# A change to a kernel

A Trainium2 kernel in raw Bass for eight cores. Each change is traced through the code before it is run; then its result is given, and at the end why.

## The inputs

The reference program's inputs, by name, type and shape, before any split over the cores:

~~~text
x: float32 [16, 128, 1024]
ctx_4096: float32 [16, 128, 1024]
L0_xattn_Wq: float32 [1024, 1024]
L0_xattn_bq: float32 [1024]
L0_xattn_Wk: float32 [1024, 256]
L0_xattn_bk: float32 [256]
L0_xattn_Wv: float32 [1024, 256]
L0_xattn_bv: float32 [256]
L0_xattn_Wo: float32 [1024, 1024]
L0_xattn_bo: float32 [1024]
L0_ffn_kernel: bool [1024, 1024]
L0_ffn_scale: float32 []
~~~

## The kernel

This version passes the check below. Parts that the changes do not touch are left out, as marked.

~~~python
import concourse.bass as bass
from concourse import mybir
F32 = mybir.dt.float32
F32R = mybir.dt.float32r
F16 = mybir.dt.float16
ALU = mybir.AluOpType
ACT = mybir.ActivationFunctionType
AX = mybir.AxisListType.X
N_CORES = 8
N_BATCH = 16
NB = N_BATCH // N_CORES
P = 128
D = 1024
KC = D // P
TOK = NB * P
HD = 32
NKV = 8
G = 4
U4 = P // HD
J = NKV // U4
KV = NKV * HD
HI, LO = 0, 1
TERMS = ((HI, HI), (HI, LO), (LO, HI))
EPS = 1e-5
SOFTMAX_SCALE = float(HD) ** -0.5
P_EXC = 0.8
N_EXC = round(D * P_EXC)
INHIBIT = -4.0
FFN_UP = 256.0
HALF = D // 2
KVX = TOK + 2 * KV
AHEAD = 3
RAW = 6
PR = 4
N_COLS = J * G + J + KV + 1
KB = 1024
WQ_PAIRS = KC // 2
KVX_CUT = TOK + KV
C_BK, C_BV, C_SCALE = J * G, J * G + J, J * G + J + KV
WQ0_AFTER = (6, 7, 7, 7)
def raw_order():
    order = []
    for k in range(KC):
        order += [("kvx", k, 0, KVX_CUT), ("kvx", k, KVX_CUT, KVX)] if k == 0 else [("kvx", k, 0, KVX)]
        order += [("wq", 0, pair) for pair in range(WQ_PAIRS) if WQ0_AFTER[pair] == k]
    order += [("wq", 1, pair) for pair in range(WQ_PAIRS)] + [("wo", k) for k in range(KC)]
    return order
RAW_CHUNKS = raw_order()
C_WQ1 = RAW_CHUNKS.index(("wq", 1, 0))
C_WO = RAW_CHUNKS.index(("wo", 0))
GROUPS = tuple((b, j) for j in range(J) for b in range(NB))
UNITS = tuple((b, j, g) for b, j in GROUPS for g in range(G))
N_UNIT = len(UNITS)
FFN_COLS = (((0, HALF), (HALF, D)), ((0, HALF), (HALF, D - P), (D - P, D)))
FFN_FIRST = (0, len(FFN_COLS[0]))
N_WARM = 24
SP_STEPS = (
    ("load_x", 0), ("load_raw", 0), ("load_raw", 1), ("load_raw", 2), ("load_raw", 3), ("load_raw", 4),
    ("load_raw", 5), ("load_x", 1), ("load_raw", 6), ("load_raw", 7), ("load_raw", 9), ("load_cols",),
    ("load_raw", 8), ("load_raw", 10), ("load_raw", 11), ("load_raw", 12), ("load_raw", 13), ("load_raw", 14),
    ("load_raw", 15), ("load_raw", 16), ("load_raw", 17), ("load_raw", 18), ("load_bo",), ("load_raw", 19),
    ("load_raw", 20), ("load_raw", 21), ("load_raw", 22), ("load_raw", 23), ("load_raw", 24), ("load_x2", 0),
    ("load_x2", 1), ("store", 0, 0), ("store", 0, 1), ("store", 1, 0), ("store", 1, 1), ("store", 1, 2),)
POOL_STEPS = (
    ("inv_std", 0), ("split_lo", 4, 0, 1), ("split_lo", 5, 0, 1), ("inv_std", 1), ("split_lo", 9, 0, 1),
    ("split_lo", 8, 0, 2), ("scale_consts",), ("split_lo", 12, 1, 2), ("split_lo", 13, 0, 2),
    ("split_lo", 14, 0, 1), ("split_lo", 15, 1, 2), ("split_lo", 16, 0, 1), ("normalise", 0),
    ("split_lo", 18, 0, 2), ("normalise", 1), ("split_lo", 18, 1, 2), ("normalise", 2), ("normalise", 3),
    ("normalise", 4), ("normalise", 5), ("split_lo", 17, 1, 2), ("normalise", 6), ("split_lo", 19, 1, 2),
    ("load_ffn",), ("normalise", 7), ("normalise", 8), ("split_lo", 20, 0, 2), ("normalise", 9),
    ("normalise", 10), ("split_lo", 20, 1, 2), ("split_lo", 21, 0, 2), ("normalise", 11), ("normalise", 12),
    ("normalise", 13), ("split_lo", 23, 1, 2), ("normalise", 14), ("normalise", 15), ("split_lo", 24, 0, 2),
    ("add_bo", 0), ("split_lo", 24, 1, 2), ("add_bo", 1), ("inv_std", 2), ("inv_std", 3),)
ACT_STEPS = (
    ("split_hi", 0), ("split_hi", 1), ("split_hi", 2), ("split_hi", 3), ("split_hi", 4), ("split_hi", 5),
    ("split_hi", 6), ("split_hi", 7), ("xt_out", 0), ("split_hi", 9), ("split_hi", 8), ("xt_out", 1),
    ("split_hi", 10), ("k_out", 0), ("split_hi", 12), ("split_hi", 11), ("k_out", 1), ("split_hi", 13),
    ("split_hi", 14), ("split_hi", 15), ("q_out", 0, 0), ("q_out", 0, 1), ("split_hi", 16), ("q_out", 0, 2),
    ("split_hi", 17), ("q_out", 0, 3), ("split_hi", 18), ("exps", 0), ("exps", 1), ("q_out", 1, 0), ("exps", 2),
    ("q_out", 1, 1), ("split_hi", 20), ("exps", 3), ("exps", 4), ("exps", 5), ("exps", 6), ("split_hi", 19),
    ("q_out", 1, 2), ("exps", 7), ("y_out", 0), ("exps", 8), ("q_out", 1, 3), ("split_hi", 21), ("pt_out", 5),
    ("exps", 9), ("exps", 10), ("exps", 11), ("exps", 12), ("y_out", 1), ("split_hi", 24), ("exps", 13),
    ("exps", 14), ("split_hi", 22), ("split_hi", 23), ("y_out", 2), ("exps", 15), ("pt_out", 14),
    ("pt_out", 15), ("y_out", 3), ("x2t_out", 0), ("x2t_out", 1),)
DVE_STEPS = (
    ("x_stats", 0), ("split_lo", 0, 0, 1), ("split_lo", 1, 0, 1), ("split_lo", 2, 0, 1), ("x_norm", 0),
    ("split_lo", 3, 0, 1), ("x_stats", 1), ("split_lo", 6, 0, 1), ("split_lo", 7, 0, 1), ("x_norm", 1),
    ("xt_out", 0), ("xt_out", 1), ("split_lo", 8, 1, 2), ("split_lo", 10, 1, 2), ("split_lo", 10, 0, 2),
    ("k_copy", 0), ("split_lo", 11, 0, 2), ("split_lo", 12, 0, 2), ("split_lo", 11, 1, 2),
    ("split_lo", 13, 1, 2), ("k_out", 0), ("q_out", 0, 0), ("k_out", 1), ("q_out", 0, 1),
    ("split_lo", 15, 0, 2), ("v_out", 0), ("q_out", 0, 2), ("row_max", 0), ("v_out", 1), ("q_out", 0, 3),
    ("row_max", 1), ("row_max", 2), ("recip", 0), ("q_out", 1, 0), ("k_copy", 1), ("recip", 1), ("row_max", 3),
    ("q_out", 1, 1), ("pt_out", 0), ("recip", 2), ("row_max", 4), ("row_max", 5), ("recip", 3), ("row_max", 6),
    ("pt_out", 1), ("recip", 4), ("pt_out", 2), ("recip", 5), ("split_lo", 17, 0, 2), ("pt_out", 3),
    ("recip", 6), ("row_max", 7), ("pt_out", 4), ("row_max", 8), ("recip", 7), ("q_out", 1, 2), ("y_out", 0),
    ("split_lo", 19, 0, 2), ("q_out", 1, 3), ("recip", 8), ("row_max", 9), ("row_max", 10), ("pt_out", 6),
    ("row_max", 11), ("recip", 9), ("pt_out", 7), ("recip", 10), ("row_max", 12), ("row_max", 13),
    ("recip", 11), ("pt_out", 8), ("recip", 12), ("row_max", 14), ("pt_out", 9), ("y_out", 1), ("pt_out", 10),
    ("recip", 13), ("split_lo", 21, 1, 2), ("pt_out", 11), ("row_max", 15), ("recip", 14),
    ("split_lo", 22, 1, 2), ("split_lo", 22, 0, 2), ("pt_out", 12), ("y_out", 2), ("recip", 15),
    ("split_lo", 23, 0, 2), ("pt_out", 13), ("x2_out", 0, 0), ("y_out", 3), ("x2_out", 0, 1), ("x2_stats", 0),
    ("x2_norm", 0), ("x2t_out", 0), ("x2_out", 1, 0), ("x2_out", 1, 1), ("x2_stats", 1), ("ffn_out", 0, 0),
    ("x2_norm", 1), ("x2t_out", 1), ("ffn_out", 0, 1), ("ffn_out", 1, 0), ("ffn_out", 1, 1), ("ffn_out", 1, 2),)
PE_STEPS = (
    ("kv_chunk", 0), ("kv_chunk", 1), ("transpose_x", 0), ("kv_chunk", 2), ("kv_chunk", 3), ("kv_chunk", 4),
    ("kv_chunk", 5), ("kv_chunk", 6), ("transpose_x", 1), ("kv_chunk", 7), ("q_steps", 0, 0, 0, 1),
    ("q_steps", 0, 2, 0, 1), ("q_steps", 0, 1, 0, 1), ("q_steps", 0, 0, 1, 2), ("q_steps", 0, 2, 1, 2),
    ("q_steps", 0, 3, 0, 1), ("q_steps", 0, 2, 2, 3), ("q_steps", 0, 0, 2, 3), ("q_steps", 0, 3, 1, 2),
    ("q_steps", 0, 2, 3, 4), ("q_steps", 0, 1, 1, 2), ("q_steps", 0, 3, 2, 3), ("q_steps", 0, 1, 2, 3),
# ... lines 110 to 132 left out
def nth(table, *step):
    at = table.index(step)
    return sum(other[0] == step[0] for other in table[:at + 1])
PT_BY_ACT = tuple(step[1] for step in ACT_STEPS if step[0] == "pt_out")
def wait(engine, semaphore, count):
    if count > 0:
        engine.wait_ge(semaphore, count)
def attention_ffn(nc, kvx, x, wq, cols, wo, bo, ffn_w, out):
    base = (nc.sbuf_base + 31) // 32 * 32
    R_KVX = base
    R_WQ0 = R_KVX + KC * 2 * KVX * 4
    R_WQ1 = R_WQ0 + 32 * KB
    R_XT = R_WQ1 + 32 * KB
    R_QY = R_XT + 16 * KB
    R_KPK = R_QY + 16 * KB
    R_X = R_KPK + 16 * KB
    R_PT = R_X + 8 * KB
    R_RAW = R_PT + 8 * KB
    R_END = R_RAW + RAW * 4 * KB
    def at(name, shape, dtype, offset):
        return nc.alloc_sbuf_tensor_at(name, shape, dtype, offset=offset)
    cursor = [R_END]
    def const(name, shape, dtype):
        size = 4
        for s in shape[1:]:
            size *= s
        t = at(name, shape, dtype, cursor[0])
        cursor[0] += (size + 31) // 32 * 32
        return t
# ... lines 162 to 164 left out
    qy = at("qy", [P, J, G, 2, TOK], F32R, R_QY)
    kpk = [at(f"kpk{j}", [P, NB, 2, 2, 2, P], F32R, R_KPK + j * 8 * KB) for j in range(J)]
# ... lines 167 to 171 left out
    WO_A = 5
# ... lines 173 to 180 left out
    ident = const("ident", [P, P], F32)
    cols_s = const("cols_s", [P, N_COLS], F32)
# ... lines 183 to 187 left out
    ve = const("ve", [P, 1], F32)
    rstd = [const(f"rstd{i}", [P, 1], F32) for i in range(2)]
    bq_d = const("bq_d", [P, J * G], F32)
    rstd_q = [const(f"rstd_q{i}", [P, 1], F32) for i in range(2)]
    rstd_inh = [const(f"rstd_inh{i}", [P, 1], F32) for i in range(2)]
    nb = [const(f"nb{i}", [P, U4], F32) for i in range(AHEAD)]
    sums = [const(f"sums{i}", [P, U4], F32) for i in range(2)]
    rsum = [const(f"rsum{i}", [P, U4], F32) for i in range(2)]
    assert cursor[0] <= nc.sbuf_usable_end, (cursor[0], nc.sbuf_usable_end)
    bank = [nc.alloc_psum_tensor(f"bank{i}", [P, HALF], F32) for i in range(8)]
    k_bank, v_bank, x_t = bank[0:2], bank[2:4], bank[6:8]
    q_bank = [bank[4:8], [bank[4], bank[5], bank[4], bank[5]]]
    score, prob_t, y_bank = bank[0:3], [bank[3], bank[6]], bank[7]
# ... lines 201 to 203 left out
    def sem(name):
        return nc.alloc_semaphore(name)
    kvx_loaded = [sem(f"kvx_loaded{i}") for i in range(KC + 1)]
    raw_loaded = [sem(f"raw_loaded{i}") for i in range(RAW)]
    x_loaded = [sem(f"x_loaded{b}") for b in range(NB)]
    x2_loaded = [sem(f"x2_loaded{b}") for b in range(NB)]
    out_stored = [sem(f"out_stored{b}") for b in range(NB)]
    const_loaded, bo_loaded, ffn_loaded = sem("const_loaded"), sem("bo_loaded"), sem("ffn_loaded")
    const_made, k_zeroed = sem("const_made"), sem("k_zeroed")
    raw_hi, raw_lo_dve, raw_lo_pool = sem("raw_hi"), sem("raw_lo_dve"), sem("raw_lo_pool")
    kv_done, k_hi, k_ready, v_ready = sem("kv_done"), sem("k_hi"), sem("k_ready"), sem("v_ready")
    k_low = sem("k_low")
    ln_stat, ln_var, ln_ve, ln_rstd, ln_scale = (
        sem("ln_stat"), sem("ln_var"), sem("ln_ve"), sem("ln_rstd"), sem("ln_scale"))
    xn_ready, xt_done, xt_hi, xt_ready = sem("xn_ready"), sem("xt_done"), sem("xt_hi"), sem("xt_ready")
    q_done, q_hi, q_ready = sem("q_done"), sem("q_hi"), sem("q_ready")
    qk_done, neg_max_ready = sem("qk_done"), sem("neg_max_ready")
    exp_done, rsum_ready, prob_ready = sem("exp_done"), sem("rsum_ready"), sem("prob_ready")
    tp_done, pv_done = sem("tp_done"), sem("pv_done")
    pt_ready_dve, pt_ready_act = sem("pt_ready_dve"), sem("pt_ready_act")
    y_hi, y_ready = sem("y_hi"), sem("y_ready")
    xbo_ready, o_done, x2_ready = sem("xbo_ready"), sem("o_done"), sem("x2_ready")
    xn2_ready, x2t_done, x2t_hi, x2t_ready = (
        sem("xn2_ready"), sem("x2t_done"), sem("x2t_hi"), sem("x2t_ready"))
    ffn_done, out_ready = sem("ffn_done"), sem("out_ready")
    N_CONST_MADE = 6
    def raw_part(i, part):
        chunk = RAW_CHUNKS[i]
        if chunk[0] == "kvx":
            _, k, c0, c1 = chunk
            return kvx_s[:, k, part, c0:c1], kvx_raw[k][:, c0:c1]
        slot = raw[slot_use(i) % RAW]
        if chunk[0] == "wq":
            _, j, pair = chunk
            return wq_s[j][:, pair, part, :, :].rearrange("p k c -> p (k c)"), slot[:, :]
        return wo_part(chunk[1], part), slot[:, :]
    def slot_use(i):
        return sum(c[0] != "kvx" for c in RAW_CHUNKS[:i])
    def kvx_count(i):
        return sum(c[0] == "kvx" for c in RAW_CHUNKS[:i])
    def slot_chunk(u):
        return [i for i, c in enumerate(RAW_CHUNKS) if c[0] != "kvx"][u]
    def wo_part(k, part):
        return wo_a[:, k, part, :] if k < WO_A else wo_b[:, k - WO_A, part, :]
    def lo_count(table, i, part):
        pieces = [step for step in table if step[0] == "split_lo"]
        return max((n + 1 for n, (_, chunk, h, halves) in enumerate(pieces)
                    if chunk == i and (part is None or halves == 1 or h == part)), default=0)
    def wait_split(engine, *chunks, part=None):
        wait(engine, raw_lo_pool, max(lo_count(POOL_STEPS, i, part) for i in chunks))
        wait(engine, raw_lo_dve, max(lo_count(DVE_STEPS, i, part) for i in chunks))
    def wait_pt(engine, units):
        by_act = sum(n < units for n in PT_BY_ACT)
        wait(engine, pt_ready_dve, units - by_act)
        wait(engine, pt_ready_act, by_act)
    def half(tile):
        return slice(tile * 2 * HD, (tile + 1) * 2 * HD), slice((1 - tile) * 2 * HD, (2 - tile) * 2 * HD)
    def k_block(u, j, part):
        return kpk[j][u * HD:(u + 1) * HD, :, u // 2, part, u % 2, :]
    def q_count(j, g):
        return j * G + g + 1
    block = nc.Block()
    with block:
        @block.sync
        def _(sp):
            def load_x(b):
                sp.dma_start(x_raw[b][:, :], x[b * P:(b + 1) * P, :]).then_inc(x_loaded[b], 16)
            def load_cols():
                sp.dma_start(cols_s[:, :], cols).then_inc(const_loaded, 16)
            def load_raw(i):
                if RAW_CHUNKS[i][0] == "kvx":
                    _, k, c0, c1 = RAW_CHUNKS[i]
                    sp.dma_start(kvx_raw[k][:, c0:c1], kvx[k, :, c0:c1]).then_inc(kvx_loaded[kvx_count(i)], 16)
                else:
                    u = slot_use(i)
                    if u >= RAW:
                        wait_split(sp, slot_chunk(u - RAW))
                    src = wq[RAW_CHUNKS[i][1], RAW_CHUNKS[i][2]] if i < C_WO else wo[RAW_CHUNKS[i][1]]
                    sp.dma_start(raw[u % RAW][:, :], src).then_inc(raw_loaded[u % RAW], 16)
            def load_bo():
                sp.wait_ge(q_done, G)
                sp.dma_start(bo_s[:, :], bo.partition_broadcast(P)).then_inc(bo_loaded, 16)
            def load_x2(b):
                sp.wait_ge(q_done, J * G)
                sp.dma_start(x2[b][:, :], x[b * P:(b + 1) * P, :]).then_inc(x2_loaded[b], 16)
            def store(b, i):
                c0, c1 = FFN_COLS[b][i]
                sp.wait_ge(out_ready, FFN_FIRST[b] + i + 1)
                sp.dma_start(out[b * P:(b + 1) * P, c0:c1], x2[b][:, c0:c1]).then_inc(out_stored[b], 16)
            for step, *i in SP_STEPS:
                if step == "load_x":
                    load_x(*i)
                elif step == "load_cols":
                    load_cols()
                elif step == "load_raw":
                    load_raw(*i)
                elif step == "load_bo":
                    load_bo()
                elif step == "load_x2":
                    load_x2(*i)
                elif step == "store":
                    store(*i)
            for b in range(NB):
                sp.wait_ge(out_stored[b], len(FFN_COLS[b]) * 16)
        @block.gpsimd
        def _(pool):
            pool.memset(ident[:, :], 0.0).then_inc(const_made, 1)
            pool.memset(minus_half[:, :], -0.5).then_inc(const_made, 1)
            pool.memset(eps_s[:, :], EPS).then_inc(const_made, 1)
            pool.wait_ge(const_made, 3)
            pool.affine_select(out=ident[:, :], in_=ident[:, :], compare_op=ALU.not_equal, fill=1.0,
                               base=0, pattern=[[-1, P]], channel_multiplier=1).then_inc(const_made, 1)
            for j in range(J):
                pool.memset(kpk[j][:, :, :, :, :, :].rearrange("p b t h s k -> p (b t h s k)").bitcast(F32),
                            0.0).then_inc(k_zeroed, 1)
            def inv_std(i):
                b = i % NB
                pool.wait_ge(ln_var, i + 1)
                pool.tensor_tensor(ve[:, :], mv[b][:, 1:2], eps_s[:, :], ALU.add).then_inc(ln_ve, 1)
                pool.wait_ge(ln_ve, i + 1)
                pool.tensor_tensor(rstd[b][:, :], ve[:, :], minus_half[:, :], ALU.pow).then_inc(ln_rstd, 1)
                pool.wait_ge(ln_rstd, i + 1)
                pool.tensor_scalar((rstd_q if i < NB else rstd_inh)[b][:, :], rstd[b][:, :],
                                   SOFTMAX_SCALE if i < NB else INHIBIT, None, ALU.mult).then_inc(ln_scale, 1)
            def split_lo(i, h, halves):
                lo, whole = raw_part(i, LO)
                hi, _ = raw_part(i, HI)
                width = whole.shape[1] // halves
                cols = slice(h * width, (h + 1) * width)
                pool.wait_ge(raw_hi, nth(ACT_STEPS, "split_hi", i))
                pool.tensor_tensor(lo[:, cols], whole[:, cols], hi[:, cols].bitcast(F32),
                                   ALU.subtract).then_inc(raw_lo_pool, 1)
            def scale_consts():
                pool.wait_ge(const_loaded, 16)
                pool.tensor_scalar(scale_d[:, :], cols_s[:, C_SCALE:C_SCALE + 1], 1.0 / FFN_UP, None,
                                   ALU.mult).then_inc(const_made, 1)
                pool.tensor_scalar(bq_d[:, :], cols_s[:, 0:J * G], SOFTMAX_SCALE, None,
                                   ALU.mult).then_inc(const_made, 1)
            def normalise(n):
                pool.wait_ge(rsum_ready, n + 1)
                pool.tensor_tensor(pr[n % PR][:, :, :], pr[n % PR][:, :, :],
                                   rsum[n % 2][:, :].unsqueeze(2).broadcast_to([P, U4, P]),
                                   ALU.mult).then_inc(prob_ready, 1)
            def add_bo(b):
                pool.wait_ge(bo_loaded, 16)
                pool.wait_ge(x2_loaded[b], 16)
                pool.tensor_tensor(x2[b][:, :], x2[b][:, :], bo_s[:, :], ALU.add).then_inc(xbo_ready, 1)
            def load_ffn():
                pool.wait_ge(q_done, J * G)
                pool.dma_start(ffn_s[:, :, :], ffn_w.rearrange("(k p) n -> p k n", p=P)).then_inc(ffn_loaded, 16)
            for step, *i in POOL_STEPS:
                if step == "split_lo":
                    split_lo(*i)
                elif step == "inv_std":
                    inv_std(*i)
                elif step == "scale_consts":
                    scale_consts()
                elif step == "normalise":
                    normalise(*i)
                elif step == "load_ffn":
                    load_ffn()
                elif step == "add_bo":
                    add_bo(*i)
        @block.scalar
        def _(act):
            def split_hi(i):
                if RAW_CHUNKS[i][0] == "kvx":
                    act.wait_ge(kvx_loaded[kvx_count(i)], 16)
                else:
                    u = slot_use(i)
                    act.wait_ge(raw_loaded[u % RAW], 16 * (u // RAW + 1))
                if i == C_WQ1:
                    wait_split(act, *[c for c in range(C_WQ1) if RAW_CHUNKS[c][0] == "kvx"])
                if i == C_WO:
                    act.wait_ge(kv_done, J + NB)
                if i == C_WO + WO_A:
                    act.wait_ge(q_done, G)
                hi, whole = raw_part(i, HI)
                act.activation(hi, whole, ACT.Copy).then_inc(raw_hi, 1)
            def xt_out(b):
                for r in range(2):
                    act.wait_ge(xt_done, 2 * b + r + 1)
                    act.activation(xt[:, 4 * r:4 * r + 4, HI, b * P:(b + 1) * P],
                                   x_t[r][:, :].rearrange("p (k t) -> p k t", k=4), ACT.Copy).then_inc(xt_hi, 1)
            def k_out(j):
                act.wait_ge(kv_done, j + 1)
                act.wait_ge(k_zeroed, j + 1)
                act.wait_ge(const_loaded, 16)
                for u in range(U4):
                    rows = slice(u * HD, (u + 1) * HD)
                    act.activation(k_block(u, j, HI), k_bank[j][rows, 0:TOK].rearrange("p (b k) -> p b k", b=NB),
                                   ACT.Identity, bias=cols_s[rows, C_BK + j:C_BK + j + 1]).then_inc(k_hi, 1)
            def q_out(j, g):
                act.wait_ge(q_done, q_count(j, g))
                act.wait_ge(const_made, N_CONST_MADE)
                m = j * G + g
                act.activation(qy[:, j, g, :, :], q_bank[j][g][:, 0:TOK].unsqueeze(1).broadcast_to([P, 2, TOK]),
                               ACT.Identity, bias=bq_d[:, m:m + 1]).then_inc(q_hi, 1)
            def exps(n):
                act.wait_ge(neg_max_ready, n + 1)
                wait(act, tp_done, n - PR + 1)
                wait(act, rsum_ready, n - 1)
                for u in range(U4):
                    last = act.activation(pr[n % PR][:, u, :], score[n % AHEAD][:, u * P:(u + 1) * P], ACT.Exp,
                                          bias=nb[n % AHEAD][:, u:u + 1],
                                          accum_out=sums[n % 2][:, u:u + 1])
                last.then_inc(exp_done, 1)
            def y_out(grp):
                b, j = GROUPS[grp]
                act.wait_ge(pv_done, grp + 1)
                act.activation(qy[:, j, :, HI, b * P:(b + 1) * P],
                               y_bank[:, :].rearrange("p (g q) -> p g q", g=G), ACT.Copy).then_inc(y_hi, 1)
            def pt_out(n):
                act.wait_ge(tp_done, n + 1)
                wait(act, pv_done, n // G - 1)
                act.activation(pt[n // G % 2][:, :, n % G, :], prob_t[n % 2][:, :].rearrange("p (u q) -> p u q", u=U4),
                               ACT.Copy).then_inc(pt_ready_act, 1)
            def x2t_out(b):
                for r in range(2):
                    act.wait_ge(x2t_done, 2 * b + r + 1)
                    act.activation(xnt[b][:, HI, 4 * r:4 * r + 4, :],
                                   x2t_bank[b][r][:, :].rearrange("p (k t) -> p k t", k=4), ACT.Copy,
                                   scale=FFN_UP).then_inc(x2t_hi, 1)
# ... lines 427 to 444 left out
        def _(dve):
            def split_lo(i, h, halves):
                lo, whole = raw_part(i, LO)
                hi, _ = raw_part(i, HI)
                width = whole.shape[1] // halves
                cols = slice(h * width, (h + 1) * width)
                dve.wait_ge(raw_hi, nth(ACT_STEPS, "split_hi", i))
                dve.tensor_tensor(lo[:, cols], whole[:, cols], hi[:, cols].bitcast(F32),
                                  ALU.subtract).then_inc(raw_lo_dve, 1)
            def ln_stats(i, src, h):
                if h == 0:
                    wait(dve, ln_var, i)
                dve.bn_stats(st[:, h, :], src[:, h * HALF:(h + 1) * HALF]).then_inc(ln_stat, 1)
            def ln_aggregate(i):
                dve.wait_ge(ln_stat, 2 * i + 2)
                dve.bn_aggr(mv[i % NB][:, :], st[:, :, :].rearrange("p a b -> p (a b)")).then_inc(ln_var, 1)
            def x_stats(b):
                dve.wait_ge(x_loaded[b], 16)
                for h in range(2):
                    ln_stats(b, x_raw[b], h)
                ln_aggregate(b)
            def x_norm(b):
                dve.wait_ge(ln_scale, b + 1)
                dve.tensor_scalar(x_raw[b][:, :], x_raw[b][:, :], mv[b][:, 0:1], rstd_q[b][:, 0:1],
                                  ALU.subtract, ALU.mult).then_inc(xn_ready, 1)
            def xt_out(b):
                for r in range(2):
                    dve.wait_ge(xt_hi, 2 * b + r + 1)
                    dst = xt[:, 4 * r:4 * r + 4, :, b * P:(b + 1) * P]
                    dve.tensor_tensor(dst[:, :, LO, :], x_t[r][:, :].rearrange("p (k t) -> p k t", k=4),
                                      dst[:, :, HI, :].bitcast(F32), ALU.subtract).then_inc(xt_ready, 1)
            def k_out(j):
                dve.wait_ge(const_loaded, 16)
                for u in range(U4):
                    rows = slice(u * HD, (u + 1) * HD)
                    dve.wait_ge(k_hi, U4 * j + u + 1)
                    dve.scalar_tensor_tensor(
                        out=k_block(u, j, LO), in0=k_bank[j][rows, 0:TOK].rearrange("p (b k) -> p b k", b=NB),
                        scalar=cols_s[rows, C_BK + j:C_BK + j + 1], in1=k_block(u, j, HI).bitcast(F32),
                        op0=ALU.add, op1=ALU.subtract).then_inc(k_low, 1)
            def k_copy(j):
                dve.wait_ge(k_hi, U4 * (j + 1))
                for tile in range(2):
                    own, other = half(tile)
                    last = dve.tensor_copy(
                        kpk[j][other, :, tile, HI, :, :].rearrange("p b s k -> p b (s k)"),
                        kpk[j][own, :, tile, HI, :, :].rearrange("p b s k -> p b (s k)"))
                last.then_inc(k_ready, 1)
            def v_out(b):
                dve.wait_ge(const_loaded, 16)
                dve.wait_ge(kv_done, J + b + 1)
                dve.tensor_tensor(v_s[:, b, :], v_bank[b][:, 0:KV], cols_s[:, C_BV:C_BV + KV],
                                  ALU.add).then_inc(v_ready, 1)
            def q_out(j, g):
                dve.wait_ge(q_hi, q_count(j, g))
                m = j * G + g
                for tile in range(2):
                    own, other = half(tile)
                    last = dve.scalar_tensor_tensor(
                        out=qy[other, j, g, tile, :], in0=q_bank[j][g][own, 0:TOK], scalar=bq_d[own, m:m + 1],
                        in1=qy[own, j, g, tile, :].bitcast(F32), op0=ALU.add, op1=ALU.subtract)
                last.then_inc(q_ready, 1)
            def row_max(n):
                dve.wait_ge(qk_done, n + 1)
                dve.tensor_reduce(nb[n % AHEAD][:, :], score[n % AHEAD][:, :].rearrange("p (u k) -> p u k", u=U4),
                                  AX, ALU.max, negate=True).then_inc(neg_max_ready, 1)
            def recip(n):
                dve.wait_ge(exp_done, n + 1)
                wait(dve, prob_ready, n - 1)
                dve.reciprocal(rsum[n % 2][:, :], sums[n % 2][:, :]).then_inc(rsum_ready, 1)
            def pt_out(n):
                dve.wait_ge(tp_done, n + 1)
                wait(dve, pv_done, n // G - 1)
                dve.tensor_copy(pt[n // G % 2][:, :, n % G, :],
                                prob_t[n % 2][:, :].rearrange("p (u q) -> p u q", u=U4)).then_inc(pt_ready_dve, 1)
            def y_out(grp):
                b, j = GROUPS[grp]
                dve.wait_ge(y_hi, grp + 1)
                dst = qy[:, j, :, :, b * P:(b + 1) * P]
                dve.tensor_tensor(dst[:, :, LO, :], y_bank[:, :].rearrange("p (g q) -> p g q", g=G),
                                  dst[:, :, HI, :].bitcast(F32), ALU.subtract).then_inc(y_ready, 1)
            def x2_out(b, h):
                dve.wait_ge(o_done, 2 * b + h + 1)
                dve.wait_ge(xbo_ready, b + 1)
                cols = slice(h * HALF, (h + 1) * HALF)
                dve.tensor_tensor(x2[b][:, cols], o_bank[b][h][:, :], x2[b][:, cols],
                                  ALU.add).then_inc(x2_ready, 1)
                dve.wait_ge(x2_ready, 2 * b + h + 1)
                ln_stats(NB + b, x2[b], h)
            def x2_stats(b):
                ln_aggregate(NB + b)
            def x2_norm(b):
                dve.wait_ge(ln_scale, NB + b + 1)
                dve.tensor_scalar(xn2[b][:, 0:N_EXC], x2[b][:, 0:N_EXC], mv[b][:, 0:1], rstd[b][:, 0:1],
                                  ALU.subtract, ALU.mult)
                dve.tensor_scalar(xn2[b][:, N_EXC:D], x2[b][:, N_EXC:D], mv[b][:, 0:1], rstd_inh[b][:, 0:1],
                                  ALU.subtract, ALU.mult).then_inc(xn2_ready, 1)
            def x2t_out(b):
                for r in range(2):
                    dve.wait_ge(x2t_hi, 2 * b + r + 1)
                    dve.scalar_tensor_tensor(
                        out=xnt[b][:, LO, 4 * r:4 * r + 4, :],
                        in0=x2t_bank[b][r][:, :].rearrange("p (k t) -> p k t", k=4), scalar=FFN_UP,
                        in1=xnt[b][:, HI, 4 * r:4 * r + 4, :],
                        op0=ALU.mult, op1=ALU.subtract).then_inc(x2t_ready, 1)
            def ffn_out(b, i):
                dve.wait_ge(ffn_done, FFN_FIRST[b] + i + 1)
                c0, c1 = FFN_COLS[b][i]
                cols = slice(c0, c1)
                dve.scalar_tensor_tensor(out=x2[b][:, cols], in0=ffn_bank[b][i][:, 0:c1 - c0], scalar=scale_d[:, 0:1],
                                         in1=x2[b][:, cols], op0=ALU.mult, op1=ALU.add).then_inc(out_ready, 1)
            for step, *i in DVE_STEPS:
                if step == "split_lo":
# ... lines 558 to 564 left out
                elif step == "k_out":
                    k_out(*i)
                elif step == "v_out":
                    v_out(*i)
                elif step == "q_out":
                    q_out(*i)
                elif step == "k_copy":
                    k_copy(*i)
                elif step == "row_max":
                    row_max(*i)
                elif step == "recip":
                    recip(*i)
                elif step == "pt_out":
                    pt_out(*i)
# ... lines 579 to 586 left out
                elif step == "x2t_out":
                    x2t_out(*i)
                elif step == "ffn_out":
                    ffn_out(*i)
        @block.tensor
        def _(pe):
            def kv_chunk(k):
                wait_split(pe, RAW_CHUNKS.index(("kvx", k, 0, KVX if k else KVX_CUT)))
                for j in range(J):
                    for w_part, c_part in TERMS:
                        last = pe.matmul(k_bank[j][:, 0:TOK],
                                         kvx_s[:, k, w_part, TOK + j * P:TOK + (j + 1) * P],
                                         kvx_s[:, k, c_part, 0:TOK],
                                         start=k == 0 and (w_part, c_part) == TERMS[0],
                                         stop=k == KC - 1 and (w_part, c_part) == TERMS[-1])
                    if k == KC - 1:
                        last.then_inc(kv_done, 1)
                if k == 0:
                    wait_split(pe, RAW_CHUNKS.index(("kvx", k, KVX_CUT, KVX)))
                for b in range(NB):
                    for c_part, w_part in TERMS:
                        last = pe.matmul(v_bank[b][:, 0:KV], kvx_s[:, k, c_part, b * P:(b + 1) * P],
                                         kvx_s[:, k, w_part, TOK + KV:TOK + 2 * KV],
                                         start=k == 0 and (c_part, w_part) == TERMS[0],
                                         stop=k == KC - 1 and (c_part, w_part) == TERMS[-1])
                    if k == KC - 1:
                        last.then_inc(kv_done, 1)
            def transpose_x(b):
                pe.wait_ge(xn_ready, b + 1)
                for r in range(2):
                    wait(pe, xt_ready, 2 * (b - 1) + r + 1)
                    for k in range(4):
                        c = 4 * r + k
                        last = pe.transpose(x_t[r][:, k * P:(k + 1) * P], x_raw[b][:, c * P:(c + 1) * P],
                                            ident[:, :])
                    last.then_inc(xt_done, 1)
            def q_steps(j, g, k0, k1):
                for k in range(k0, k1):
                    if k == 0 and j == 0:
                        pe.wait_ge(xt_ready, 2 * NB)
                    if k == 0 and j == 1:
                        pe.wait_ge(q_ready, q_count(0, g) if g < 2 else q_count(1, g - 2))
                    wait_split(pe, RAW_CHUNKS.index(("wq", j, k // 2)), part=k % 2)
                    for w_part, x_part in TERMS:
                        last = pe.matmul(q_bank[j][g][:, 0:TOK],
                                         wq_s[j][:, k // 2, w_part, k % 2, g * P:(g + 1) * P], xt[:, k, x_part, :],
                                         start=k == 0 and (w_part, x_part) == TERMS[0],
                                         stop=k == KC - 1 and (w_part, x_part) == TERMS[-1])
                    if k == KC - 1:
                        last.then_inc(q_done, 1)
            def scores(n):
                b, j, g = UNITS[n]
                pe.wait_ge(q_ready, q_count(j, g))
                if (b, g) == (0, 0):
                    pe.wait_ge(k_low, U4 * (j + 1))
                    pe.wait_ge(k_ready, j + 1)
                if n == 1:
                    pe.wait_ge(k_low, U4 * J)
                if n == 2:
                    pe.wait_ge(v_ready, 1)
                wait(pe, exp_done, n - AHEAD + 1)
                for tile in range(2):
                    for k_p in (HI, LO):
                        last = pe.matmul(score[n % AHEAD][:, tile * 2 * P:(tile + 1) * 2 * P],
                                         qy[:, j, g, tile, b * P:(b + 1) * P],
                                         kpk[j][:, b, tile, k_p, :, :].rearrange("p s k -> p (s k)"),
                                         start=k_p == HI, stop=k_p == LO)
                last.then_inc(qk_done, 1)
            def transpose_p(n):
                pe.wait_ge(prob_ready, n + 1)
                if n == 0:
                    pe.wait_ge(v_ready, NB)
                if n == 1:
                    pe.wait_ge(q_ready, q_count(0, 2))
                wait_pt(pe, n - 1)
                for u in range(U4):
                    last = pe.transpose(prob_t[n % 2][:, u * P:(u + 1) * P], pr[n % PR][:, u, :], ident[:, :])
                last.then_inc(tp_done, 1)
            def attend(grp):
                b, j = GROUPS[grp]
                wait_pt(pe, G * (grp + 1))
                if grp == 0:
                    pe.wait_ge(q_ready, q_count(0, 3))
                wait(pe, y_ready, grp)
                for u in range(U4):
                    head = j * U4 + u
                    last = pe.matmul(y_bank[u * HD:(u + 1) * HD, :], v_s[:, b, head * HD:(head + 1) * HD],
                                     pt[grp % 2][:, u, :, :].rearrange("p g q -> p (g q)"), start=True, stop=True)
                last.then_inc(pv_done, 1)
# ... lines 676 to 693 left out
            def transpose_x2(b):
                pe.wait_ge(xn2_ready, b + 1)
                if b == 0:
                    wait_pt(pe, N_UNIT)
                    pe.wait_ge(exp_done, N_UNIT)
                for r in range(2):
                    for k in range(4):
                        c = 4 * r + k
                        last = pe.transpose(x2t_bank[b][r][:, k * P:(k + 1) * P],
                                            xn2[b][:, c * P:(c + 1) * P], ident[:, :])
                    last.then_inc(x2t_done, 1)
            def ffn(b, s0, s1):
                for s in range(s0, s1):
# ... lines 707 to 716 left out
                    for part in (HI, LO):
                        last = pe.matmul(ffn_bank[b][i][:, 0:c1 - c0], xnt[b][:, part, k, :], ffn_s[:, k, c0:c1],
                                         start=k == 0 and part == HI, stop=k == KC - 1 and part == LO)
                    if k == KC - 1:
                        last.then_inc(ffn_done, 1)
            pe.wait_ge(const_made, 4)
            for _ in range(N_WARM):
                pe.transpose(x_t[1][:, 0:P], ident[:, :], ident[:, :])
            for step, *i in PE_STEPS:
                if step == "kv_chunk":
                    kv_chunk(*i)
                elif step == "transpose_x":
                    transpose_x(*i)
                elif step == "q_steps":
# ... lines 731 to 743 left out
def kernel(x, ctx_4096, L0_xattn_Wq, L0_xattn_bq, L0_xattn_Wk, L0_xattn_bk, L0_xattn_Wv, L0_xattn_bv,
# ... lines 745 to 771 left out
    args = [nc.dram_tensor(n, a.shape, mybir.dt.from_np(a.dtype), kind="ExternalInput").ap()
            for n, a in in_maps[0].items()]
    out = nc.dram_tensor("out", (TOK, D), F32, kind="ExternalOutput").ap()
# ... lines 775 to 778 left out
~~~

## The check

Each version is built for the chip and then run in the instruction-level simulator with its race detector on. The run must end, and the outputs must be finite and agree with the reference within bounds. A version can fail by a data race, a semaphore race, a deadlock, NaN or inf, wrong values, a read of memory that it has not written, or a refusal by the build. The simulator fills memory that was never written with NaN and refuses most reads of bytes that still belong to an earlier tile.

## Change 1, to the kernel above

~~~diff
--- before.py
+++ after.py
@@ -53,13 +53,15 @@
 N_UNIT = len(UNITS)
 FFN_COLS = (((0, HALF), (HALF, D)), ((0, HALF), (HALF, D - P), (D - P, D)))
 FFN_FIRST = (0, len(FFN_COLS[0]))
-N_WARM = 24
+N_WARM = 16
+N_FILL = 28
 SP_STEPS = (
-    ("load_x", 0), ("load_raw", 0), ("load_raw", 1), ("load_raw", 2), ("load_raw", 3), ("load_raw", 4),
-    ("load_raw", 5), ("load_x", 1), ("load_raw", 6), ("load_raw", 7), ("load_raw", 9), ("load_cols",),
+    ("load_raw", 0), ("load_raw", 1), ("load_raw", 2), ("load_x", 0), ("load_raw", 3), ("load_raw", 4),
+    ("load_x", 1), ("load_raw", 5), ("load_raw", 6), ("load_raw", 7), ("load_raw", 9), ("load_cols",),
     ("load_raw", 8), ("load_raw", 10), ("load_raw", 11), ("load_raw", 12), ("load_raw", 13), ("load_raw", 14),
-    ("load_raw", 15), ("load_raw", 16), ("load_raw", 17), ("load_raw", 18), ("load_bo",), ("load_raw", 19),
-    ("load_raw", 20), ("load_raw", 21), ("load_raw", 22), ("load_raw", 23), ("load_raw", 24), ("load_x2", 0),
+    ("spread_k", 0), ("spread_k", 1), ("load_raw", 15), ("load_raw", 16), ("load_raw", 17), ("load_raw", 18),
+    ("load_bo",), ("load_raw", 19), ("load_raw", 20), ("load_raw", 21), ("load_raw", 22), ("load_raw", 23),
+    ("load_raw", 24), ("move_q", 0), ("move_q", 1), ("move_q", 2), ("move_q", 3), ("load_x2", 0),
     ("load_x2", 1), ("store", 0, 0), ("store", 0, 1), ("store", 1, 0), ("store", 1, 1), ("store", 1, 2),)
 POOL_STEPS = (
     ("inv_std", 0), ("split_lo", 4, 0, 1), ("split_lo", 5, 0, 1), ("inv_std", 1), ("split_lo", 9, 0, 1),
@@ -86,21 +88,21 @@
     ("x_stats", 0), ("split_lo", 0, 0, 1), ("split_lo", 1, 0, 1), ("split_lo", 2, 0, 1), ("x_norm", 0),
     ("split_lo", 3, 0, 1), ("x_stats", 1), ("split_lo", 6, 0, 1), ("split_lo", 7, 0, 1), ("x_norm", 1),
     ("xt_out", 0), ("xt_out", 1), ("split_lo", 8, 1, 2), ("split_lo", 10, 1, 2), ("split_lo", 10, 0, 2),
-    ("k_copy", 0), ("split_lo", 11, 0, 2), ("split_lo", 12, 0, 2), ("split_lo", 11, 1, 2),
-    ("split_lo", 13, 1, 2), ("k_out", 0), ("q_out", 0, 0), ("k_out", 1), ("q_out", 0, 1),
-    ("split_lo", 15, 0, 2), ("v_out", 0), ("q_out", 0, 2), ("row_max", 0), ("v_out", 1), ("q_out", 0, 3),
-    ("row_max", 1), ("row_max", 2), ("recip", 0), ("q_out", 1, 0), ("k_copy", 1), ("recip", 1), ("row_max", 3),
-    ("q_out", 1, 1), ("pt_out", 0), ("recip", 2), ("row_max", 4), ("row_max", 5), ("recip", 3), ("row_max", 6),
-    ("pt_out", 1), ("recip", 4), ("pt_out", 2), ("recip", 5), ("split_lo", 17, 0, 2), ("pt_out", 3),
-    ("recip", 6), ("row_max", 7), ("pt_out", 4), ("row_max", 8), ("recip", 7), ("q_out", 1, 2), ("y_out", 0),
-    ("split_lo", 19, 0, 2), ("q_out", 1, 3), ("recip", 8), ("row_max", 9), ("row_max", 10), ("pt_out", 6),
-    ("row_max", 11), ("recip", 9), ("pt_out", 7), ("recip", 10), ("row_max", 12), ("row_max", 13),
-    ("recip", 11), ("pt_out", 8), ("recip", 12), ("row_max", 14), ("pt_out", 9), ("y_out", 1), ("pt_out", 10),
-    ("recip", 13), ("split_lo", 21, 1, 2), ("pt_out", 11), ("row_max", 15), ("recip", 14),
-    ("split_lo", 22, 1, 2), ("split_lo", 22, 0, 2), ("pt_out", 12), ("y_out", 2), ("recip", 15),
-    ("split_lo", 23, 0, 2), ("pt_out", 13), ("x2_out", 0, 0), ("y_out", 3), ("x2_out", 0, 1), ("x2_stats", 0),
-    ("x2_norm", 0), ("x2t_out", 0), ("x2_out", 1, 0), ("x2_out", 1, 1), ("x2_stats", 1), ("ffn_out", 0, 0),
-    ("x2_norm", 1), ("x2t_out", 1), ("ffn_out", 0, 1), ("ffn_out", 1, 0), ("ffn_out", 1, 1), ("ffn_out", 1, 2),)
+    ("split_lo", 11, 0, 2), ("split_lo", 12, 0, 2), ("split_lo", 11, 1, 2), ("split_lo", 13, 1, 2),
+    ("k_out", 0), ("q_out", 0, 0), ("k_out", 1), ("q_out", 0, 1), ("split_lo", 15, 0, 2), ("v_out", 0),
+    ("q_out", 0, 2), ("row_max", 0), ("v_out", 1), ("q_out", 0, 3), ("row_max", 1), ("row_max", 2),
+    ("recip", 0), ("q_out", 1, 0), ("recip", 1), ("row_max", 3), ("q_out", 1, 1), ("pt_out", 0), ("recip", 2),
+    ("row_max", 4), ("row_max", 5), ("recip", 3), ("row_max", 6), ("pt_out", 1), ("recip", 4), ("pt_out", 2),
+    ("recip", 5), ("split_lo", 17, 0, 2), ("pt_out", 3), ("recip", 6), ("row_max", 7), ("pt_out", 4),
+    ("row_max", 8), ("recip", 7), ("q_out", 1, 2), ("y_out", 0), ("split_lo", 19, 0, 2), ("q_out", 1, 3),
+    ("recip", 8), ("row_max", 9), ("row_max", 10), ("pt_out", 6), ("row_max", 11), ("recip", 9), ("pt_out", 7),
+    ("recip", 10), ("row_max", 12), ("row_max", 13), ("recip", 11), ("pt_out", 8), ("recip", 12),
+    ("row_max", 14), ("pt_out", 9), ("y_out", 1), ("pt_out", 10), ("recip", 13), ("split_lo", 21, 1, 2),
+    ("pt_out", 11), ("row_max", 15), ("recip", 14), ("split_lo", 22, 1, 2), ("split_lo", 22, 0, 2),
+    ("pt_out", 12), ("y_out", 2), ("recip", 15), ("split_lo", 23, 0, 2), ("pt_out", 13), ("x2_out", 0, 0),
+    ("y_out", 3), ("x2_out", 0, 1), ("x2_stats", 0), ("x2_norm", 0), ("x2t_out", 0), ("x2_out", 1, 0),
+    ("x2_out", 1, 1), ("x2_stats", 1), ("ffn_out", 0, 0), ("x2_norm", 1), ("x2t_out", 1), ("ffn_out", 0, 1),
+    ("ffn_out", 1, 0), ("ffn_out", 1, 1), ("ffn_out", 1, 2),)
 PE_STEPS = (
     ("kv_chunk", 0), ("kv_chunk", 1), ("transpose_x", 0), ("kv_chunk", 2), ("kv_chunk", 3), ("kv_chunk", 4),
     ("kv_chunk", 5), ("kv_chunk", 6), ("transpose_x", 1), ("kv_chunk", 7), ("q_steps", 0, 0, 0, 1),
@@ -191,6 +193,8 @@
     rstd_q = [const(f"rstd_q{i}", [P, 1], F32) for i in range(2)]
     rstd_inh = [const(f"rstd_inh{i}", [P, 1], F32) for i in range(2)]
     nb = [const(f"nb{i}", [P, U4], F32) for i in range(AHEAD)]
+    q_low = [const(f"q_low{i}", [P, TOK], F32R) for i in range(2)]
+    k_split = [at(f"k_split{j}", [P, 2, TOK], F32R, r) for j, r in enumerate((R_PT, cursor[0] - 2 * KB))]
     sums = [const(f"sums{i}", [P, U4], F32) for i in range(2)]
     rsum = [const(f"rsum{i}", [P, U4], F32) for i in range(2)]
     assert cursor[0] <= nc.sbuf_usable_end, (cursor[0], nc.sbuf_usable_end)
@@ -211,8 +215,10 @@
     const_loaded, bo_loaded, ffn_loaded = sem("const_loaded"), sem("bo_loaded"), sem("ffn_loaded")
     const_made, k_zeroed = sem("const_made"), sem("k_zeroed")
     raw_hi, raw_lo_dve, raw_lo_pool = sem("raw_hi"), sem("raw_lo_dve"), sem("raw_lo_pool")
-    kv_done, k_hi, k_ready, v_ready = sem("kv_done"), sem("k_hi"), sem("k_ready"), sem("v_ready")
+    kv_done, k_hi, v_ready = sem("kv_done"), sem("k_hi"), sem("v_ready")
     k_low = sem("k_low")
+    k_spread = [sem(f"k_spread{j}") for j in range(J)]
+    q_moved = [sem(f"q_moved{g}") for g in range(G)]
     ln_stat, ln_var, ln_ve, ln_rstd, ln_scale = (
         sem("ln_stat"), sem("ln_var"), sem("ln_ve"), sem("ln_rstd"), sem("ln_scale"))
     xn_ready, xt_done, xt_hi, xt_ready = sem("xn_ready"), sem("xt_done"), sem("xt_hi"), sem("xt_ready")
@@ -227,6 +233,7 @@
         sem("xn2_ready"), sem("x2t_done"), sem("x2t_hi"), sem("x2t_ready"))
     ffn_done, out_ready = sem("ffn_done"), sem("out_ready")
     N_CONST_MADE = 6
+    N_SPREAD = 3 * U4
     def raw_part(i, part):
         chunk = RAW_CHUNKS[i]
         if chunk[0] == "kvx":
@@ -258,8 +265,6 @@
         wait(engine, pt_ready_act, by_act)
     def half(tile):
         return slice(tile * 2 * HD, (tile + 1) * 2 * HD), slice((1 - tile) * 2 * HD, (2 - tile) * 2 * HD)
-    def k_block(u, j, part):
-        return kpk[j][u * HD:(u + 1) * HD, :, u // 2, part, u % 2, :]
     def q_count(j, g):
         return j * G + g + 1
     block = nc.Block()
@@ -280,6 +285,23 @@
                         wait_split(sp, slot_chunk(u - RAW))
                     src = wq[RAW_CHUNKS[i][1], RAW_CHUNKS[i][2]] if i < C_WO else wo[RAW_CHUNKS[i][1]]
                     sp.dma_start(raw[u % RAW][:, :], src).then_inc(raw_loaded[u % RAW], 16)
+            def spread_k(j):
+                sp.wait_ge(k_zeroed, j + 1)
+                sp.wait_ge(k_hi, j + 1)
+                sp.wait_ge(k_low, j + 1)
+                for u in range(U4):
+                    own = slice(u * HD, (u + 1) * HD)
+                    low = slice((u + 2) % U4 * HD, ((u + 2) % U4 + 1) * HD)
+                    for rows, part in ((own, HI), (low, HI), (own, LO)):
+                        sp.dma_start(kpk[j][rows, :, u // 2, part, u % 2, :].bitcast(F32),
+                                     k_split[j][own, part, :].rearrange("p (b k) -> p b k", b=NB).bitcast(F32)
+                                     ).then_inc(k_spread[j], 16)
+            def move_q(g):
+                sp.wait_ge(q_ready, q_count(1, g))
+                for tile in range(2):
+                    own, other = half(tile)
+                    sp.dma_start(qy[other, 1, g, tile, :].bitcast(F32),
+                                 q_low[g % 2][own, :].bitcast(F32)).then_inc(q_moved[g], 16)
             def load_bo():
                 sp.wait_ge(q_done, G)
                 sp.dma_start(bo_s[:, :], bo.partition_broadcast(P)).then_inc(bo_loaded, 16)
@@ -297,6 +319,10 @@
                     load_cols()
                 elif step == "load_raw":
                     load_raw(*i)
+                elif step == "spread_k":
+                    spread_k(*i)
+                elif step == "move_q":
+                    move_q(*i)
                 elif step == "load_bo":
                     load_bo()
                 elif step == "load_x2":
@@ -387,12 +413,9 @@
                                    x_t[r][:, :].rearrange("p (k t) -> p k t", k=4), ACT.Copy).then_inc(xt_hi, 1)
             def k_out(j):
                 act.wait_ge(kv_done, j + 1)
-                act.wait_ge(k_zeroed, j + 1)
                 act.wait_ge(const_loaded, 16)
-                for u in range(U4):
-                    rows = slice(u * HD, (u + 1) * HD)
-                    act.activation(k_block(u, j, HI), k_bank[j][rows, 0:TOK].rearrange("p (b k) -> p b k", b=NB),
-                                   ACT.Identity, bias=cols_s[rows, C_BK + j:C_BK + j + 1]).then_inc(k_hi, 1)
+                act.activation(k_split[j][:, HI, :], k_bank[j][:, 0:TOK], ACT.Identity,
+                               bias=cols_s[:, C_BK + j:C_BK + j + 1]).then_inc(k_hi, 1)
             def q_out(j, g):
                 act.wait_ge(q_done, q_count(j, g))
                 act.wait_ge(const_made, N_CONST_MADE)
@@ -475,21 +498,10 @@
                                       dst[:, :, HI, :].bitcast(F32), ALU.subtract).then_inc(xt_ready, 1)
             def k_out(j):
                 dve.wait_ge(const_loaded, 16)
-                for u in range(U4):
-                    rows = slice(u * HD, (u + 1) * HD)
-                    dve.wait_ge(k_hi, U4 * j + u + 1)
-                    dve.scalar_tensor_tensor(
-                        out=k_block(u, j, LO), in0=k_bank[j][rows, 0:TOK].rearrange("p (b k) -> p b k", b=NB),
-                        scalar=cols_s[rows, C_BK + j:C_BK + j + 1], in1=k_block(u, j, HI).bitcast(F32),
-                        op0=ALU.add, op1=ALU.subtract).then_inc(k_low, 1)
-            def k_copy(j):
-                dve.wait_ge(k_hi, U4 * (j + 1))
-                for tile in range(2):
-                    own, other = half(tile)
-                    last = dve.tensor_copy(
-                        kpk[j][other, :, tile, HI, :, :].rearrange("p b s k -> p b (s k)"),
-                        kpk[j][own, :, tile, HI, :, :].rearrange("p b s k -> p b (s k)"))
-                last.then_inc(k_ready, 1)
+                dve.wait_ge(k_hi, j + 1)
+                dve.scalar_tensor_tensor(
+                    out=k_split[j][:, LO, :], in0=k_bank[j][:, 0:TOK], scalar=cols_s[:, C_BK + j:C_BK + j + 1],
+                    in1=k_split[j][:, HI, :].bitcast(F32), op0=ALU.add, op1=ALU.subtract).then_inc(k_low, 1)
             def v_out(b):
                 dve.wait_ge(const_loaded, 16)
                 dve.wait_ge(kv_done, J + b + 1)
@@ -498,6 +510,15 @@
             def q_out(j, g):
                 dve.wait_ge(q_hi, q_count(j, g))
                 m = j * G + g
+                if j == 1:
+                    if g < 2:
+                        dve.wait_ge(k_spread[1], 16 * N_SPREAD)
+                    else:
+                        dve.wait_ge(q_moved[g - 2], 2 * 16)
+                    dve.scalar_tensor_tensor(
+                        out=q_low[g % 2][:, :], in0=q_bank[j][g][:, 0:TOK], scalar=bq_d[:, m:m + 1],
+                        in1=qy[:, j, g, 0, :].bitcast(F32), op0=ALU.add, op1=ALU.subtract).then_inc(q_ready, 1)
+                    return
                 for tile in range(2):
                     own, other = half(tile)
                     last = dve.scalar_tensor_tensor(
@@ -568,8 +589,6 @@
                     v_out(*i)
                 elif step == "q_out":
                     q_out(*i)
-                elif step == "k_copy":
-                    k_copy(*i)
                 elif step == "row_max":
                     row_max(*i)
                 elif step == "recip":
@@ -590,6 +609,9 @@
                     ffn_out(*i)
         @block.tensor
         def _(pe):
+            def warm(n):
+                for _ in range(n):
+                    pe.transpose(x_t[1][:, 0:P], ident[:, :], ident[:, :])
             def kv_chunk(k):
                 wait_split(pe, RAW_CHUNKS.index(("kvx", k, 0, KVX if k else KVX_CUT)))
                 for j in range(J):
@@ -611,6 +633,8 @@
                                          stop=k == KC - 1 and (c_part, w_part) == TERMS[-1])
                     if k == KC - 1:
                         last.then_inc(kv_done, 1)
+                if k == 0:
+                    warm(N_FILL)
             def transpose_x(b):
                 pe.wait_ge(xn_ready, b + 1)
                 for r in range(2):
@@ -636,12 +660,14 @@
                         last.then_inc(q_done, 1)
             def scores(n):
                 b, j, g = UNITS[n]
-                pe.wait_ge(q_ready, q_count(j, g))
+                if j == 0:
+                    pe.wait_ge(q_ready, q_count(j, g))
+                elif b == 0:
+                    pe.wait_ge(q_moved[g], 2 * 16)
                 if (b, g) == (0, 0):
-                    pe.wait_ge(k_low, U4 * (j + 1))
-                    pe.wait_ge(k_ready, j + 1)
+                    pe.wait_ge(k_spread[j], 16 * N_SPREAD)
                 if n == 1:
-                    pe.wait_ge(k_low, U4 * J)
+                    pe.wait_ge(k_low, J)
                 if n == 2:
                     pe.wait_ge(v_ready, 1)
                 wait(pe, exp_done, n - AHEAD + 1)
@@ -720,8 +746,7 @@
                     if k == KC - 1:
                         last.then_inc(ffn_done, 1)
             pe.wait_ge(const_made, 4)
-            for _ in range(N_WARM):
-                pe.transpose(x_t[1][:, 0:P], ident[:, :], ident[:, :])
+            warm(N_WARM)
             for step, *i in PE_STEPS:
                 if step == "kv_chunk":
                     kv_chunk(*i)
~~~

### Trace

1. The diff, hunk by hunk.
 - Constants: `N_WARM` 24→16, new `N_FILL = 28`. `SP_STEPS` reorders the first loads, puts `spread_k` 0 and 1 between `load_raw` 14 and 15, and puts `move_q` 0..3 after `load_raw` 24.
 - `DVE_STEPS`: both `k_copy` entries go; the rest keeps its order. `ACT_STEPS`, `POOL_STEPS` and the printed `PE_STEPS` lines are not in the diff.
 - SBUF: new `q_low[0..1]`, and `k_split[0]` at `R_PT`, `k_split[1]` at `cursor[0] - 2 * KB`.
 - Semaphores: `k_ready` goes; `k_spread[j]` and `q_moved[g]` come; `N_SPREAD = 12`. `k_block` goes.
 - SP: new `spread_k` (12 DMAs per j) and `move_q` (2 DMAs per g), plus dispatch.
 - ACT `k_out`: one activation into `k_split[j][:, HI, :]`, without the `k_zeroed` wait.
 - DVE `k_out`: one instruction into `k_split[j][:, LO, :]`; `k_copy` removed; `q_out` takes a new path for j = 1.
 - PE: `warm`, filler after `kv_chunk(0)`, new waits in `scores`.

2. Addresses of the new tensors. TOK = 2·128 = 256, so each `q_low` takes 1 KiB. The `k_split` line runs after both, so `cursor[0] - 2 * KB` is the start of `q_low[0]`, and `k_split[1]` (2·256·4 = 2 KiB) covers exactly both `q_low` tiles. Does the new `q_low` write destroy K data that is still to be read? `q_out(1, 0)` and `q_out(1, 1)` do `dve.wait_ge(k_spread[1], 16 * N_SPREAD)`, which is 192, the sum of 12 DMAs at 16 each. The Trainium skill's DMA page says that only the full increment means all data landed; here the wait is for the total of all twelve, so every read of `k_split[1]` is over. Uses with g = 2, 3 wait for `q_moved[g - 2]` at 32, both moves of that slot. Closed.

3. `k_split[0]` lies on the first 2 KiB of `R_PT`, the region named for `pt`. Can `pt_out(0)` overwrite it early? That step waits for `tp_done` 1, which comes from `transpose_p(0)`, which needs the normalised output of `exps(0)`, which needs `scores(0)`. `scores(0)` does `pe.wait_ge(k_spread[j], 16 * N_SPREAD)` for j = 0. The chain orders all 12 reads first. The placement of `pt` itself is left out.

4. Contents of `kpk`. The removed `k_copy` put the HI rows of a tile into the opposite half, 64 partitions away, at the same tile and s. The new low slice is `(u + 2) % U4`: u = 0 goes to rows 64..95, u = 1 to 96..127, u = 2 to 0..31, u = 3 to 32..63. Tile u // 2 and s u % 2 agree. The LO part goes to the own rows only, as before, and the rest keeps the zeros that `sp.wait_ge(k_zeroed, j + 1)` guarantees. Both sides are [32, 2, 128]. Both sides are bitcast to F32; since the DMA page says a float32r destination always casts and a cast needs GpSimd, the bitcast keeps these a plain HWDGE copy. Contents are right.

5. `move_q`: for tile 0, `q_low` rows 0..63 go to `qy` rows 64..127; for tile 1, rows 64..127 go to 0..63. The old code had the same mapping. The DVE read of `qy[:, j, g, 0, :]` is over when `q_ready` rises, and `move_q` waits for `q_count(1, g)`. `scores` with j = 1, b = 0 waits for both moves; b = 1 comes later on the same engine. Closed.

6. `warm(N_FILL)` writes `x_t[1]`, bank 7, between `kv_chunk(0)` and `kv_chunk(1)`, whose open accumulations sit in banks 0..3. `transpose_x` overwrites bank 7 later from the same queue, and matmuls complete in program order by the TensorE page. No other engine has yet read bank 7. Closed.

7. The new SP waits stand in front of later loads. First the chunk numbers: kvx 0 has two pieces (0, 1), kvx 1..6 are 2..7, wq0 pair 0 is 8, kvx 7 is 9, wq0 pairs 1..3 are 10..12, wq1 pairs are 13..16, wo is 17..24. Chunk 15 is therefore wq1 pair 2, not a kvx chunk, with `slot_use(15)` = 6 (chunks 8, 10, 11, 12, 13, 14), slot 0. Its `split_hi` waits for `raw_loaded[0]` at 16·2 = 32, which only `load_raw(15)` can supply after `load_raw(8)` gave 16.

8. Does `spread_k(0)` pass? It needs `k_hi` 1 and `k_low` 1. ACT `k_out(0)` follows `split_hi` 10 and needs `kv_done` 1; loads 0..10 are already issued. DVE `k_out(0)` follows `("split_lo", 13, 1, 2)`, which needs `split_hi` 13; on ACT that is after `k_out` 1, and load 13 precedes the spread on SP. So `k_low` reaches 1 and the 12 DMAs are issued.

9. Does `spread_k(1)` pass? It does `sp.wait_ge(k_low, j + 1)`, that is 2, which DVE `k_out(1)` alone supplies. The new DVE order is `("k_out", 0), ("q_out", 0, 0), ("k_out", 1)`. The step between does `dve.wait_ge(q_hi, q_count(j, g))`, that is `q_hi` ≥ 1. That first increment comes from ACT `q_out(0, 0)`.
 In `ACT_STEPS` the order is `("split_hi", 13), ("split_hi", 14), ("split_hi", 15), ("q_out", 0, 0)`. So ACT must first pass `split_hi(15)`, which waits for `raw_loaded[0]` ≥ 32. The load of chunk 15 stands on SP as `("spread_k", 0), ("spread_k", 1), ("load_raw", 15)`, behind the wait in question.

10. Can anything break the ring? Each engine runs its stream in order, and a wait holds what follows on it. `q_hi` is incremented nowhere else, `k_low` nowhere but DVE `k_out`, and `raw_loaded[0]` only by SP loads. Before the change the loads 15 and 16 had only the `wait_split` of an older slot in front of them, so ACT could pass. The ring is SP `spread_k(1)` → DVE `k_out(1)` behind `q_out(0, 0)` → ACT `q_out(0, 0)` behind `split_hi(15)` → SP `load_raw(15)`. It does not depend on timing.

11. The remaining place, `move_q` behind `load_raw(24)`: that load has u = 15 and waits for the split of chunk 18, which Pool finishes after `normalise` 1; `load_raw(23)` waits for chunk 17, after `normalise` 5. Both units have j = 0 and need no `move_q`, so there is no second ring here.

12. Space grows by 2 KiB; the total cannot be formed since const lines are left out. The new DVE and ACT operands take one PSUM input with SBUF inputs all starting at partition 0. No fault stands ahead of the one in steps 9 and 10, which is met on every schedule. The forecast is that the run stops with SP, DVE and ACT waiting on each other, before any score is computed for j = 1 or any output stored.

Verdict before the run: it deadlocks (chance of passing: 3 in 100).

### Result

The version deadlocked.

~~~text
DeadlockException: Deadlock detected!
simulate(): machine quiescent with 20 timeline(s) still parked — deadlock:
  core 0 I-1132: parked on SemWait { wait: SyncWait { sync_type: semaphore, id: 150, ant_name: Some("q_ready"), wait_mode: sem_ge_imm, wait_value: Some(1), wait_reg: None }, receive_overhead_ns: 12 }
  core 0 I-155: parked on SemWait { wait: SyncWait { sync_type: semaphore, id: 132, ant_name: Some("k_low"), wait_mode: sem_ge_imm, wait_value: Some(2), wait_reg: None }, receive_overhead_ns: 0 }
  core 0 I-263: parked on SemWait { wait: SyncWait { sync_type: semaphore, id: 126, ant_name: Some("raw_hi"), wait_mode: sem_ge_imm, wait_value: Some(16), wait_reg: None }, receive_overhead_ns: 35 }
[cut]
~~~

## Trying a fix

Steps 9 and 10 found this ring: the park on k_low at 2 is spread_k(1), and raw_hi at 16 is the split of chunk 15. The repair must free k_low from q_hi; DVE k_out(1) before q_out(0, 0) does so and keeps the spreads early.

~~~diff
--- before.py
+++ after.py
@@ -90,5 +90,5 @@
     ("xt_out", 0), ("xt_out", 1), ("split_lo", 8, 1, 2), ("split_lo", 10, 1, 2), ("split_lo", 10, 0, 2),
     ("split_lo", 11, 0, 2), ("split_lo", 12, 0, 2), ("split_lo", 11, 1, 2), ("split_lo", 13, 1, 2),
-    ("k_out", 0), ("q_out", 0, 0), ("k_out", 1), ("q_out", 0, 1), ("split_lo", 15, 0, 2), ("v_out", 0),
+    ("k_out", 0), ("k_out", 1), ("q_out", 0, 0), ("q_out", 0, 1), ("split_lo", 15, 0, 2), ("v_out", 0),
     ("q_out", 0, 2), ("row_max", 0), ("v_out", 1), ("q_out", 0, 3), ("row_max", 1), ("row_max", 2),
     ("recip", 0), ("q_out", 1, 0), ("recip", 1), ("row_max", 3), ("q_out", 1, 1), ("pt_out", 0), ("recip", 2),
~~~

DVE k_out(1) needs k_hi 2, which ACT gives before split_hi 13, and DVE has already passed a split of chunk 13. So k_low reaches 2 without load_raw(15). The swap adds no semaphore count and no space. The remaining risk is a fault that the deadlock hid: move_q behind load_raw(24) against the left-out part of PE_STEPS, or an overlap with a left-out tensor near R_PT. Neither shows in the printed lines. Chance of passing: 88 in 100.

The patched version passed the check.

The run confirms that this one swap ends the deadlock in the simulator; the patched version was not run on a chip. It cures the fault: `k_low` reaches 2 without `q_hi`, and all hunks of the change stay. It gives up `q_out(0, 0)` ahead of `k_out(1)` on DVE. "The repair must free k_low from q_hi" is too strong: `load_raw(15)` put before `spread_k(1)` on SP would also open the ring (not run).

## Why change 1 failed

The rule comes from the code: a wait holds everything behind it in its stream. In the passing kernel `k_out(1)` also followed `q_out(0, 0)`, but SP had no K wait in front of load 15, only `wait_split` on chunk 8. A chip would hang as well (not run); the Trainium skill's page on hangs names unsatisfiable semaphore waits as a cause.

The trace in hindsight. Steps 9 and 10 decided it, and they hold.

The park on `q_ready` at 1 is PE's and follows from the ring: DVE `q_out(0, 0)`, which would give the first count, never passes its wait on `q_hi`, so no score was computed.

The patched version keeps the lines examined in steps 2 to 6 and 11: the overlay of `q_low` on `k_split[1]`, the early use of `R_PT`, the `kpk` layout, the filler transposes, and `move_q` behind `load_raw(24)`. It passed with all of them, though no run tested any of them alone. Space in step 12 rested on left-out lines; the build took it.

To carry over. When work moves from one engine to DMAs on a queue that also issues loads, follow each new wait on that queue back through the producing engines' step tables, and check that none of them needs a load, or any other step, standing behind the wait.
